# A change to a kernel

A Trainium2 kernel in Tile for eight cores. Each change is traced through the code before it is run; then its result is given, and at the end why.

## The inputs

From the reference program:

~~~python
kernel_name = 'mk_seq_postln_d1_jaxref_r8_093476'
_drawn_inputs = setup_float32
def setup_float32(seed: int=0):
    np.random.seed(seed)
    _w = jnp.asarray
    def _L0_attn_setup():
        import jax, jax.numpy as jnp
        import numpy as np
        HIDDEN = 256
        HEADS = 16
        HEAD_DIM = HIDDEN // HEADS
        NEG = -10000000000.0
        key = jax.random.key(0)
        k1, k2, k3 = jax.random.split(key, 3)
        x = jax.random.normal(k1, (2, 256, HIDDEN), dtype=jnp.float32)
        w_qkv = jax.random.normal(k2, (HIDDEN, 3 * HIDDEN), dtype=jnp.float32) / np.sqrt(HIDDEN)
        w_out = jax.random.normal(k3, (HIDDEN, HIDDEN), dtype=jnp.float32) / np.sqrt(HIDDEN)
        return {'x': x, 'w_qkv': w_qkv, 'w_out': w_out}
    _L0_attn_in = _L0_attn_setup()
    def _L0_ffn_setup():
        import jax, jax.numpy as jnp
        import numpy as np
        NUM_EXPERTS = 32
        TOP_K = 4
        HIDDEN = 256
        INTER = 96
        key = jax.random.key(0)
        k1, k2, k3, k4 = jax.random.split(key, 4)
        hidden_states = jax.random.normal(k1, (4, 64, HIDDEN), dtype=jnp.float32)
        gate = jax.random.normal(k2, (HIDDEN, NUM_EXPERTS), dtype=jnp.float32) * 0.02
        gate_up_proj = jax.random.normal(k3, (NUM_EXPERTS, HIDDEN, 2 * INTER), dtype=jnp.float32) * 0.02
        down_proj = jax.random.normal(k4, (NUM_EXPERTS, INTER, HIDDEN), dtype=jnp.float32) * 0.02
        return {'hidden_states': hidden_states, 'gate': gate, 'gate_up_proj': gate_up_proj, 'down_proj': down_proj}
    _L0_ffn_in = _L0_ffn_setup()
    _d = {'L0_attn_x': _L0_attn_in['x'], 'L0_attn_w_qkv': _L0_attn_in['w_qkv'], 'L0_attn_w_out': _L0_attn_in['w_out'], 'L0_ffn_gate': _L0_ffn_in['gate'], 'L0_ffn_gate_up_proj': _L0_ffn_in['gate_up_proj'], 'L0_ffn_down_proj': _L0_ffn_in['down_proj']}
    _x0 = _d['L0_attn_x']
    _d['L0_attn_x'] = jax.random.normal(jax.random.fold_in(jax.random.key(0), 1), (4, 512, 256), dtype=_x0.dtype)
    del _x0
    return _d
def setup_float32(seed=0):
    import zlib
    import numpy as np
    out = dict(_drawn_inputs(seed))
    spreads = {}
    factors = {'L0_ffn_gate': 8.0, 'L0_ffn_gate_up_proj': 8.0, 'L0_ffn_down_proj': 8.0}
    for name, (base, spread) in spreads.items():
        noise = np.random.default_rng([zlib.crc32(name.encode()), seed]).standard_normal(out[name].shape)
        drawn = base * np.exp(spread * noise) if base else spread * noise
        out[name] = jnp.asarray(drawn.astype(out[name].dtype))
    for name, factor in factors.items():
        out[name] = (out[name] * factor).astype(out[name].dtype)
    return out
def setup_inputs():
    return {k: jnp.asarray(v).astype(jnp.bfloat16) for k, v in setup_float32(0).items()}
~~~

## The kernel

This version passes the check below.

~~~python
import contextlib
import ml_dtypes
import numpy as np
from concourse import bass, mybir
from concourse.masks import make_identity
from concourse.libnrt import (
    PhysicalAddress,
    get_dma_mask_from_physical,
    logical_to_physical_core_id,
)
FP32 = mybir.dt.float32
BF16 = mybir.dt.bfloat16
I32 = mybir.dt.int32
AF = mybir.ActivationFunctionType
ALU = mybir.AluOpType
AX = mybir.AxisListType
SUM_LIMIT = 1e18
def input_shard_spec():
    return {"L0_attn_x": (("core_a", "core_b"), None, None)}
NEG = -1e30
def mask_table():
    r, par, k = np.meshgrid(np.arange(128) % 64, np.arange(2), np.arange(128), indexing="ij")
    return np.where(k <= 2 * r + par, 0.0, NEG).astype(ml_dtypes.bfloat16)
def gather_route(arm):
    rank = arm.logical % 8
    base = arm.logical - rank
    def phys(r):
        return logical_to_physical_core_id(base + r, arm.node_id_4, trn_type="TRN2")
    lead = phys(0)
    masks = [get_dma_mask_from_physical(phys(r), lead) for r in range(8)]
    return rank, PhysicalAddress.from_phys(lead, node_id=arm.node_id_4), masks
def kernel(tc, ins, outs):
    nc = tc.nc
    x_d = ins["L0_attn_x"]
    wqkv_d = ins["L0_attn_w_qkv"]
    wout_d = ins["L0_attn_w_out"]
    gate_d = ins["L0_ffn_gate"]
    gup_d = ins["L0_ffn_gate_up_proj"]
    dwn_d = ins["L0_ffn_down_proj"]
    out = outs[0]
    mask_d = nc.inline_tensor(mask_table())
    with contextlib.ExitStack() as st:
        cp = st.enter_context(tc.sbuf_pool(name="const", bufs=1))
        wk = st.enter_context(tc.sbuf_pool(name="work", bufs=2))
        hp = st.enter_context(tc.sbuf_pool(name="hwork", bufs=8))
        big = st.enter_context(tc.psum_pool(name="big", bufs=3))
        accp = st.enter_context(tc.psum_pool(name="accp", bufs=1))
        miscp = st.enter_context(tc.psum_pool(name="miscp", bufs=1))
        wqkvr = wqkv_d.rearrange("(p c) n -> p c n", c=2)
        xr = x_d[0].rearrange("(t p) h -> p t h", p=128)
        wqk_raw = cp.tile([128, 2, 2, 256], BF16, name="wqk_raw")
        x_sb = cp.tile([128, 4, 256], BF16, name="x_sb")
        wv = cp.tile([128, 2, 256], BF16, name="wv")
        nc.sync.dma_start(out=x_sb[:, 0:2], in_=xr[:, 0:2])
        nc.scalar.dma_start(out=wqk_raw[:, :, 1], in_=wqkvr[:, :, 256:512])
        nc.sync.dma_start(out=wqk_raw[:, :, 0], in_=wqkvr[:, :, 0:256])
        nc.scalar.dma_start(out=x_sb[:, 2:4], in_=xr[:, 2:4])
        masks2 = cp.tile([128, 2, 128], BF16, name="masks2")
        nc.scalar.dma_start(out=masks2[:], in_=mask_d[:, :, :])
        mask = cp.tile([128, 128], BF16, name="mask")
        nc.sync.dma_start(out=wv[:], in_=wqkvr[:, :, 512:768])
        par = nc.sync.partition_id() % 2
        gate = cp.tile([128, 2, 32], BF16, name="gate")
        wout = cp.tile([128, 2, 256], BF16, name="wout")
        x_loc = cp.tile([128, 2, 256], BF16, name="x_loc")
        xq = x_d[0].rearrange("(t i q) h -> q i t h", q=2, i=128)
        wgu = []
        rows = [cp.tile([128, 8, 384], BF16, name=f"rows{q}") for q in range(2)]
        dwn = cp.tile([128, 8, 3, 256], BF16, name="dwn")
        def load_experts(q):
            w = cp.tile([128, 2, 2, 8, 96], BF16, name=f"wgu{q}")
            if q < 2:
                for a in range(2):
                    e0 = 8 * q + 4 * a
                    nc.sync.dma_start(out=rows[q][:, 4 * a:4 * a + 4], in_=gup_d[e0:e0 + 4].rearrange("e (p c) f -> p e (c f)", c=2))
            else:
                for c in range(2):
                    for gu in range(2):
                        nc.sync.dma_start(out=w[:, c, gu],
                                          in_=gup_d[8 * q:8 * q + 8, c::2, 96 * gu:96 * gu + 96].rearrange("e p f -> p e f"))
            wgu.append(w)
            nc.sync.dma_start(
                out=dwn[:, 2 * q:2 * q + 2],
                in_=dwn_d[8 * q:8 * q + 8].rearrange("(g a) (b j) d -> (a b) g j d", a=4, j=3),
            )
        nc.sync.dma_start(out=wout[:], in_=wout_d.rearrange("(p c) n -> p c n", c=2))
        nc.sync.dma_start(out=x_loc[:], in_=xq[bass.ds(par, 1)])
        nc.sync.dma_start(out=gate[:], in_=gate_d.rearrange("(p c) n -> p c n", c=2))
        for q in range(4):
            load_experts(q)
        warm = cp.tile([128, 512], BF16, name="warm")
        ident = cp.tile([128, 128], BF16, name="ident")
        wq = cp.tile([128, 2, 2, 8, 32], BF16, name="wq")
        P_A = cp.tile([128, 16, 256], BF16, name="P_A")
        P_B = cp.tile([128, 16, 512], BF16, name="P_B")
        V = cp.tile([128, 4, 16, 17], BF16, name="V")
        xTh = [cp.tile([128, 2, 256], BF16, name=f"xT{i}") for i in range(2)]
        iota = cp.tile([128, 4, 32], mybir.dt.uint32, name="iota")
        econ = cp.tile([128, 4], FP32, name="econ")
        mhalf = cp.tile([128, 1], FP32, name="mhalf")
        eps = cp.tile([128, 1], FP32, name="eps")
        ones = cp.tile([128, 1], BF16, name="ones")
        e4 = cp.tile([128, 32], BF16, name="e4")
        E128 = cp.tile([128, 32, 32], BF16, name="E128")
        def constants_1():
            nc.vector.memset(warm[:], 0.0)
            make_identity(nc, ident[:])
            nc.vector.memset(wq[:, :, 0, :, 16:32], 0.0)
            nc.gpsimd.memset(wq[:, :, 1, :, 0:16], 0.0)
            for i in range(2):
                nc.vector.memset(xTh[i][:], 0.0)
            gpar = nc.gpsimd.partition_id() % 2
            nc.gpsimd.memset(eps[:], 1e-5)
            nc.gpsimd.memset(ones[:], 1.0)
            nc.gpsimd.memset(econ[:], float(np.e))
            nc.gpsimd.memset(mhalf[:], -0.5)
            nc.gpsimd.memset(V[:, :, :, 16:17], 1.0)
            nc.gpsimd.tensor_copy(out=mask[:, None], in_=masks2[:, bass.ds(gpar, 1), :])
            nc.gpsimd.memset(P_A[:, :, 0:64], 0.0)
            nc.gpsimd.memset(P_B[:, :, 0:64], 0.0)
            nc.gpsimd.iota(iota[:], pattern=[[0, 4], [1, 32]], base=0, channel_multiplier=0)
        def constants_2():
            with nc.allow_low_precision("sums of one entry"):
                nc.vector.reduce_sum(out=e4[:], in_=ident[:].rearrange("p (k e) -> p e k", k=4), axis=AX.X)
            nc.gpsimd.tensor_copy(out=E128[:], in_=e4[:, :, None].to_broadcast([128, 32, 32]))
        def order_rows(q):
            for a in range(2):
                for c in range(2):
                    nc.gpsimd.tensor_copy(
                        out=wgu[q][:, c, :, 4 * a:4 * a + 4, :],
                        in_=rows[q][:, 4 * a:4 * a + 4, 192 * c:192 * c + 192].rearrange("p e (gu f) -> p gu e f", gu=2))
        ppar = nc.tensor.partition_id() % 2
        kT = cp.tile([128, 2, 512], BF16, name="kT")
        qT = cp.tile([128, 2, 2, 256], BF16, name="qT")
        mine = cp.tile([128, 2, 256], BF16, name="mine")
        def keep_warm(ap, n=1):
            for _ in range(n):
                nc.tensor.matmul(ap, lhsT=warm[:, 0:128], rhs=warm[:, 0:ap.free_size()], start=True, stop=True)
        def xh(hf):
            return xTh[hf][:]
        def own(hf, c):
            return xTh[hf][:, c, :].rearrange("p (i q) -> p q i", q=2)[:, bass.ds(ppar, 1), :]
        def transpose_x(hf, n):
            pt = accp.tile([128, 1024], BF16, name="acc")
            if n:
                keep_warm(pt[:].bitcast(FP32), n)
                for i in range(2):
                    for c in range(2):
                        nc.tensor.matmul(pt[:].bitcast(FP32)[:, 0:128], lhsT=warm[:, 0:128], rhs=own(i, c), start=True, stop=True)
            for c in range(2):
                for t in range(2):
                    nc.tensor.transpose(pt[:, 256 * c + 128 * t:256 * c + 128 * t + 128], x_sb[:, 2 * hf + t, c::2], ident[:])
            nc.vector.tensor_copy(out=xh(hf), in_=pt[:, 0:512].rearrange("p (c n) -> p c n", c=2))
        def project_k(hf, G, pk):
            for c in range(2):
                nc.tensor.matmul(pk, lhsT=wqk_raw[:, c, 1, 128 * G:128 * G + 128], rhs=xh(hf)[:, c, :], start=(c == 0), stop=(c == 1))
        def copy_k(hf, G, pk):
            nc.vector.tensor_copy(out=kT[:, G, 256 * hf:256 * hf + 256], in_=pk)
        def project_q(hf, G, pq):
            for e in range(2):
                for c in range(2):
                    nc.tensor.matmul(pq[:, 128 * e:128 * e + 128], lhsT=wq[:, c, e, 4 * G:4 * G + 4, :],
                                     rhs=own(hf, c), start=(c == 0), stop=(c == 1))
        def copy_q(hf, G, pq, copy):
            copy(out=qT[:, :, G, 128 * hf:128 * hf + 128], in_=pq.rearrange("p (e n) -> p e n", e=2))
        def project_kq(hf, G, pp):
            project_k(hf, G, pp[:, 0:256])
            project_q(hf, G, pp[:, 256:512])
            copy_k(hf, G, pp[:, 0:256])
            copy_q(hf, G, pp[:, 256:512], nc.vector.tensor_copy)
        def project_v(kt, pv_):
            for c in range(2):
                nc.tensor.matmul(pv_, lhsT=xh(kt // 2)[:, c, 128 * (kt % 2):128 * (kt % 2) + 128], rhs=wv[:, c, :],
                                 start=(c == 0), stop=(c == 1))
        def copy_v(kt, pv_, copy=nc.vector.tensor_copy):
            n = pv_.free_size() // 256
            copy(out=V[:, kt:kt + n, :, 0:16], in_=pv_.rearrange("p (n h d) -> p n h d", n=n, d=16))
        flags = cp.tile([1, 1], I32, name="flags")
        def check_sums(rc):
            low = wk.tile([128, 16], FP32, name="low")
            rc = rc[:].rearrange("p h o -> p (h o)")
            nc.vector.tensor_scalar(out=low[:], in0=rc, scalar1=1.0 / SUM_LIMIT, scalar2=None, op0=ALU.is_lt)
            yield
            bad = wk.tile([128, 16], BF16, name="bad")
            nc.vector.scalar_tensor_tensor(out=bad[:], in0=rc, scalar=SUM_LIMIT, in1=low[:], op0=ALU.is_gt, op1=ALU.max)
            yield bad
        def raise_flag(bads):
            pf = miscp.tile([1, 16], FP32, name="misc")
            for i, bad in enumerate(bads):
                nc.tensor.matmul(pf[:], lhsT=ones[:], rhs=bad[:], start=(i == 0), stop=(i == len(bads) - 1))
            with nc.allow_low_precision("small counts"):
                nc.vector.reduce_max(out=flags[:], in_=pf[:], axis=AX.X)
        def score(dst, G, j, e, k0, q0, n):
            rows = slice(32 * j, 32 * j + 32)
            nc.tensor.matmul(dst, lhsT=kT[rows, G, k0:k0 + 128], rhs=qT[rows, e, G, q0:q0 + n],
                             start=False, stop=True, tile_position=(32 * j, 0), skip_group_check=True)
        def mask_scores(dst, half=None):
            rows = slice(0, 128) if half is None else slice(64 * half, 64 * half + 64)
            eye = ident[rows, 64 * (half or 0):64 * (half or 0) + 64]
            for _ in range(len(dst.shape) - 2):
                eye = eye[:, None]
            nc.tensor.matmul(dst, lhsT=mask[rows, :],
                             rhs=eye.to_broadcast([rows.stop - rows.start] + list(dst.shape)[1:]),
                             start=True, stop=True, tile_position=(rows.start, 0), skip_group_check=True)
        def score_tile():
            return big.tile([128, 2, 512], FP32, name="big")
        def scores_A(G):
            ps = [score_tile() for _ in range(2)]
            for jp in range(2):
                for jj in range(2):
                    mask_scores(ps[jp][:, jj, 0:384].rearrange("p (e b k) -> p e b k", e=2, k=64)[:, :, 0:2], jj)
            for e in range(2):
                for w0, k0, q0, nq in ((64, 0, 0, 128), (0, 128, 64, 64)):
                    for j in range(4):
                        c0 = 192 * e + w0
                        score(ps[j // 2][:, j % 2, c0:c0 + nq], G, j, e, k0, q0, nq)
            for jp in range(2):
                h0 = 8 * G + 4 * jp
                nc.scalar.activation(out=P_A[:, h0:h0 + 4, 64:256].rearrange("p (jj e) k -> p jj e k", e=2),
                                     in_=ps[jp][:, :, 0:384].rearrange("p b (e k) -> p b e k", e=2), func=AF.Exp, scale=0.25)
        def scores_B(G, e, warm=0):
            ps = [score_tile() for _ in range(2)]
            keep_warm(ps[0][:, 0], warm)
            for jp in range(2):
                for jj in range(2):
                    mask_scores(ps[jp][:, jj, :].rearrange("p (n k) -> p n k", k=64)[:, 0:6:5, :], jj)
            for kt in range(4):
                for j in range(4):
                    nq = 64 if kt == 3 else 128
                    c0 = 0 if kt == 3 else 64 + 128 * kt
                    score(ps[j // 2][:, j % 2, c0:c0 + nq], G, j, e, 128 * kt, 256 - nq, nq)
            for jp in range(2):
                h0 = 8 * G + 4 * jp + e
                nc.scalar.activation(out=P_B[:, h0:h0 + 3:2, 64:512], in_=ps[jp][:, :, 0:448], func=AF.Exp, scale=0.25)
        def head(h):
            return h // 8, h % 8 // 2, h % 2
        def redo_scores(t):
            nk = 4 if t else 2
            q0 = 128 * t
            with tc.sbuf_pool(name=f"fb{t}", bufs=1) as fp:
                mx = fp.tile([128, 16], FP32, name="mx")
                m2 = fp.tile([128, 1], FP32, name="m2")
                sm = fp.tile([128, 256], FP32, name="sm")
                cmask = fp.tile([128, 2, 128], FP32, name="cmask")
                pm = miscp.tile([128, 128], FP32, name="misc")
                nc.tensor.matmul(pm[:], lhsT=ident[:], rhs=mask[:], start=True, stop=True)
                nc.vector.memset(cmask[0:64, 1], NEG)
                nc.vector.memset(cmask[64:128, 0], 0.0)
                for b in range(2):
                    nc.vector.tensor_copy(out=cmask[64 * b:64 * b + 64, b], in_=pm[64 * b:64 * b + 64])
                for h in range(16):
                    G, j, e = head(h)
                    rows = slice(32 * j, 32 * j + 32)
                    ps = miscp.tile([128, 512], FP32, name="misc")
                    nc.tensor.matmul(ps[:, 0:128 * nk], lhsT=qT[rows, e, G, q0:q0 + 128],
                                     rhs=kT[rows, G, 0:128 * nk], start=True, stop=True, tile_position=(32 * j, 0))
                    nc.vector.tensor_tensor(out=sm[:], in0=ps[:, 128 * nk - 256:128 * nk], in1=cmask[:].rearrange("p b k -> p (b k)"), op=ALU.add)
                    nc.vector.reduce_max(out=mx[:, h:h + 1], in_=sm[:], axis=AX.X)
                    if t:
                        nc.vector.reduce_max(out=m2[:], in_=ps[:, 0:256], axis=AX.X)
                        nc.vector.tensor_tensor(out=mx[:, h:h + 1], in0=mx[:, h:h + 1], in1=m2[:], op=ALU.max)
                nm = fp.tile([128, 128], BF16, name="nm")
                nc.vector.memset(nm[:], 0.0)
                nc.vector.tensor_scalar(out=nm[:, 0:16], in0=mx[:], scalar1=-1.0, scalar2=None, op0=ALU.mult)
                pn = miscp.tile([128, 128], BF16, name="misc")
                nc.tensor.transpose(pn[:], nm[:], ident[:])
                nmT = fp.tile([128, 128], BF16, name="nmT")
                nc.vector.tensor_copy(out=nmT[:], in_=pn[:])
                sel = fp.tile([128, 16, 128], BF16, name="sel")
                nc.vector.tensor_copy(out=sel[:], in_=ident[:, 0:16, None].to_broadcast([128, 16, 128]))
                def shifted(dst, h, k0, r0, nq):
                    score(dst, *head(h), k0, q0 + r0, nq)
                    nc.tensor.matmul(dst, lhsT=sel[:, h, :], rhs=nmT[:, r0:r0 + nq], start=False, stop=True, skip_group_check=True)
                for h in range(16):
                    ps = miscp.tile([128, 512], FP32, name="misc")
                    if t:
                        mask_scores(ps[:].rearrange("p (n k) -> p n k", k=64)[:, 0:6:5, :])
                        for kt in range(3):
                            shifted(ps[:, 64 + 128 * kt:192 + 128 * kt], h, 128 * kt, 0, 128)
                        shifted(ps[:, 0:64], h, 384, 64, 64)
                        nc.scalar.activation(out=P_B[:, h, 64:512], in_=ps[:, 0:448], func=AF.Exp, scale=0.25)
                    else:
                        mask_scores(ps[:, 0:128].rearrange("p (n k) -> p n k", k=64))
                        shifted(ps[:, 64:192], h, 0, 0, 128)
                        shifted(ps[:, 0:64], h, 128, 64, 64)
                        nc.scalar.activation(out=P_A[:, h, 64:256], in_=ps[:, 0:192], func=AF.Exp, scale=0.25)
        def pv(t, po, heads):
            P = P_B if t else P_A
            nk = 4 if t else 2
            for h in heads:
                for kt in range(nk):
                    z = 0 if kt == nk - 1 else 128 + 128 * kt
                    nc.tensor.matmul(po[:, h, :], lhsT=P[:, h, z:z + 128], rhs=V[:, kt, h, :],
                                     start=(kt == 0), stop=(kt == nk - 1))
        def reciprocals(po):
            rc = wk.tile([128, 16, 1], FP32, name="rc")
            nc.vector.reciprocal(out=rc[:], in_=po[:, :, 16:17])
            return rc
        def normalise(po, rc):
            at = wk.tile([128, 16, 16], BF16, name="at")
            nc.vector.tensor_tensor(out=at[:], in0=po[:, :, 0:16], in1=rc[:].to_broadcast([128, 16, 16]), op=ALU.mult)
            return at
        def two_transposes(pool, name):
            return pool.tile([128, 2, 128], BF16, name=name)[:]
        def transpose_attn(at, ptr):
            atf = at[:].rearrange("p h d -> p (h d)")
            for c in range(2):
                nc.tensor.transpose(ptr[:, c, :], atf[:, c::2], ident[:])
            aT = wk.tile([128, 2, 128], BF16, name="aT")
            nc.vector.tensor_copy(out=aT[:], in_=ptr)
            return aT
        def out_project(t, aT, py):
            nc.tensor.matmul(py, lhsT=ident[:], rhs=x_loc[:, t, :], start=True, stop=False)
            for c in range(2):
                nc.tensor.matmul(py, lhsT=aT[:, c, :], rhs=wout[:, c, :], start=False, stop=(c == 1))
        def bn(py):
            stt = wk.tile([128, 6], FP32, name="stt")
            nc.vector.bn_stats(out=stt[:], in_=py)
            return stt
        def aggregate(stt):
            mv = wk.tile([128, 2], FP32, name="mv")
            nc.vector.bn_aggr(out=mv[:], in_=stt[:])
            return mv
        def rsqrt_var(mv):
            rs = wk.tile([128, 1], FP32, name="rs")
            ve = wk.tile([128, 1], FP32, name="ve")
            nc.vector.tensor_scalar(out=ve[:], in0=mv[:, 1:2], scalar1=1e-5, scalar2=None, op0=ALU.add)
            nc.gpsimd.tensor_tensor(out=rs[:], in0=ve[:], in1=mhalf[:], op=ALU.pow)
            return rs
        def centre(py, mv):
            c = wk.tile([128, 256], FP32, name="c")
            nc.vector.tensor_scalar(out=c[:], in0=py, scalar1=mv[:, 0:1], scalar2=None, op0=ALU.subtract)
            return c
        def ln(py):
            mv = aggregate(bn(py))
            rs = rsqrt_var(mv)
            return centre(py, mv), rs
        def scale(dst, c, rs):
            nc.vector.tensor_scalar(out=dst, in0=c[:], scalar1=rs[:], scalar2=None, op0=ALU.mult)
        def norm1_hi(hl, c, rs):
            scale(hl[:, 0, :], c, rs)
        def norm1_x(c, rs):
            x1 = wk.tile([128, 256], FP32, name="x1")
            scale(x1[:], c, rs)
            return x1
        def norm1_lo(hl, x1):
            nc.vector.tensor_tensor(out=hl[:, 1, :], in0=x1[:], in1=hl[:, 0, :], op=ALU.subtract)
        def transpose_h(hl, hT, s, ptr):
            for c in range(2):
                nc.tensor.transpose(ptr[:, c, :], hl[:, s, c::2], ident[:])
            nc.vector.tensor_copy(out=hT[:, s], in_=ptr)
        def redo(t, hl, hT):
            redo_scores(t)
            po = miscp.tile([128, 16, 17], FP32, name="misc")
            pv(t, po, range(16))
            aT = transpose_attn(normalise(po, reciprocals(po)), two_transposes(miscp, "misc"))
            py = miscp.tile([128, 256], FP32, name="misc")
            out_project(t, aT, py[:])
            mr = ln(py[:])
            norm1_hi(hl, *mr)
            norm1_lo(hl, norm1_x(*mr))
            for s in range(2):
                transpose_h(hl, hT, s, two_transposes(miscp, "misc"))
        def logits(hT, pool=miscp, name="misc"):
            pl = pool.tile([128, 32], FP32, name=name)
            for s in range(2):
                for c in range(2):
                    nc.tensor.matmul(pl[:], lhsT=hT[:, s, c, :], rhs=gate[:, c, :], start=(s + c == 0), stop=(s + c == 2))
            return pl
        def route_1a(pl):
            mx = wk.tile([128, 8], FP32, name="mx")
            nc.vector.max(out=mx[:], in_=pl[:])
            yield
            dm = wk.tile([128, 4], FP32, name="dm")
            nc.vector.tensor_scalar(out=dm[:], in0=mx[:, 0:4], scalar1=mx[:, 0:1], scalar2=None, op0=ALU.subtract)
            ix = wk.tile([128, 8], mybir.dt.uint32, name="ix")
            nc.vector.max_index(out=ix[:], in_max=mx[:], in_values=pl[:])
            yield dm, ix
        def weigh(dm, ix):
            ex = wk.tile([128, 4], FP32, name="ex")
            nc.gpsimd.tensor_tensor(out=ex[:], in0=econ[:], in1=dm[:], op=ALU.pow)
            oh = wk.tile([128, 4, 32], BF16, name="oh")
            nc.vector.tensor_tensor(out=oh[:], in0=iota[:], in1=ix[:, 0:4, None].to_broadcast([128, 4, 32]), op=ALU.is_equal)
            yield
            sm = wk.tile([128, 1], FP32, name="sm")
            nc.vector.reduce_sum(out=sm[:], in_=ex[:], axis=AX.X)
            yield
            rsm = wk.tile([128, 1], FP32, name="rsm")
            nc.vector.reciprocal(out=rsm[:], in_=sm[:])
            yield
            ow = wk.tile([128, 4, 32], BF16, name="ow")
            nc.vector.scalar_tensor_tensor(out=ow[:], in0=oh[:], scalar=rsm[:], in1=ex[:, :, None].to_broadcast([128, 4, 32]),
                                           op0=ALU.mult, op1=ALU.mult)
            yield ow
        def route_2a(ow):
            ptt = miscp.tile([128, 128], BF16, name="misc")
            nc.tensor.transpose(ptt[:], ow[:].rearrange("p k e -> p (k e)"), ident[:])
            return ptt
        def route_2b(ptt):
            rT = wk.tile([128, 128], BF16, name="rT")
            nc.vector.tensor_copy(out=rT[:], in_=ptt[:])
            return rT
        def route_3(rT, R, hf, pr, copy):
            for eg in range(4):
                nc.tensor.matmul(pr[:, eg, :], lhsT=E128[:, 16 * hf + 4 * eg:16 * hf + 4 * eg + 4, :], rhs=rT[:], start=True, stop=True)
            copy(out=R[:, 4 * hf:4 * hf + 4, :], in_=pr)
        def spread_weights(t, rT):
            R[t] = wk.tile([128, 8, 128], BF16, name="R")
            pr = score_tile()[:].rearrange("p h (g n) -> p h g n", n=128)
            for hf in range(2):
                for eg in range(4):
                    e0 = 16 * hf + 4 * eg
                    nc.tensor.matmul(pr[:, hf, eg, :], lhsT=E128[:, e0:e0 + 4, :], rhs=rT[:], start=True, stop=True)
            for hf in range(2):
                nc.scalar.copy(out=R[t][:, 4 * hf:4 * hf + 4, :], in_=pr[:, hf])
                yield
        def residual(po, hl):
            for s in range(2):
                nc.tensor.matmul(po[:], lhsT=ident[:], rhs=hl[:, s, :], start=(s == 0), stop=False)
        def gate_up_half(hT, eg, gu, pg):
            for j in range(3):
                for c in range(2):
                    w = wgu[eg // 2][:, c, gu, 4 * (eg % 2):4 * (eg % 2) + 4, :].rearrange("p a f -> p (a f)")[:, j::3]
                    nc.tensor.matmul(pg[:, 128 * j:128 * j + 128], lhsT=w, rhs=hT[:, 0, c, :], start=(c == 0), stop=(c == 1))
        def gate_up(hT, eg, up=None):
            pg = score_tile()
            pg = [pg[:, 0], pg[:, 1] if up is None else up]
            for gu in range(2):
                gate_up_half(hT, eg, gu, pg[gu])
                yield pg
        def act_0(pg):
            s = hp.tile([128, 384], BF16, name="s")
            nc.scalar.activation(out=s[:], in_=pg[0][:, 0:384], func=AF.Silu)
            return s
        def act_1(s, pg, pool=False):
            h1 = hp.tile([128, 384], BF16, name="h1")
            eng = nc.gpsimd if pool else nc.vector
            eng.tensor_tensor(out=h1[:], in0=s[:], in1=pg[1][:, 0:384], op=ALU.mult)
            return h1
        def redo_gate_up(hT, eg, h1):
            for gu in range(2):
                pg = miscp.tile([128, 384], FP32, name="misc")
                gate_up_half(hT, eg, gu, pg)
                if gu == 0:
                    nc.scalar.activation(out=h1[:], in_=pg[:], func=AF.Silu)
                else:
                    nc.vector.tensor_tensor(out=h1[:], in0=h1[:], in1=pg[:], op=ALU.mult)
        def act_2(h1, R, eg, pool):
            h2 = hp.tile([128, 3, 128], BF16, name="h2")
            eng = nc.gpsimd if pool else nc.vector
            eng.tensor_tensor(out=h2[:], in0=h1[:].rearrange("p (j n) -> p j n", j=3),
                              in1=R[:, eg:eg + 1, :].to_broadcast([128, 3, 128]), op=ALU.mult)
            return h2
        def down(po, h2, eg, fresh=False):
            for j in range(3):
                nc.tensor.matmul(po[:], lhsT=h2[:, j, :], rhs=dwn[:, eg, j, :], start=(fresh and eg + j == 0), stop=(eg == 7 and j == 2))
        def norm2(y, dst, mv, rs):
            nc.vector.tensor_scalar(out=dst, in0=y, scalar1=mv[:, 0:1], scalar2=rs[:], op0=ALU.subtract, op1=ALU.mult)
        def norm2_last(po):
            mv = aggregate(bn(po[:]))
            rs = wk.tile([128, 1], FP32, name="rs")
            nc.scalar.activation(out=rs[:], in_=mv[:, 1:2], func=AF.Abs_reciprocal_sqrt, bias=eps[:], scale=1.0)
            norm2(po[:], mine[:, 1, :], mv, rs)
        def redo_experts(t, hl, hT, R):
            rT = route_2b(route_2a(list(weigh(*list(route_1a(logits(hT)))[-1]))[-1]))
            for hf in range(2):
                route_3(rT, R, hf, miscp.tile([128, 4, 128], FP32, name="misc")[:], nc.vector.tensor_copy)
            po = accp.tile([128, 256], FP32, name="acc")
            residual(po, hl)
            for eg in range(8):
                h1 = hp.tile([128, 384], BF16, name="h1")
                redo_gate_up(hT, eg, h1)
                down(po, act_2(h1, R, eg, False), eg)
            again = wk.tile([128, 256], BF16, name="again")
            scale(again[:], *ln(po[:]))
            nc.gpsimd.tensor_copy(out=mine[:, t, :], in_=again[:])
        every = cp.tile([128, 2, 8, 256], BF16, name="every")
        tcc = st.enter_context(tc.collective(replica_groups=[list(range(8))], shared_outs=[every[:]], sems=2))
        def send(arm, t):
            rank, lead, masks = gather_route(arm)
            tcc.remote_dma(every[:, t, rank, :], mine[:, t, :], remote_sem=tcc.sems[t],
                           pid=lead.pnc, routing_id=lead.rid, dma_engine_mask=masks[rank])
        def store_rows(t, first, last):
            n, p = divmod(first, 2)
            o = out[:, 256 * t:256 * t + 256, :].rearrange("n (i p) h -> i n p h", p=2)
            if last - first > 1:
                nc.sync.dma_start(out=o[:, n:last // 2].rearrange("i n p h -> i n (p h)"),
                                  in_=every[:, t, first:last, :].rearrange("i (n p) h -> i n (p h)", p=2))
            else:
                nc.sync.dma_start(out=o[:, n, p], in_=every[:, t, first, :] if first else mine[:, t, :])
        def sent(arm, t, first):
            masks = gather_route(arm)[2]
            tcc.wait_inc(tcc.sems[t], sum(m.bit_count() for m in masks[first:]), acquire=[every[:, t]])
        senders = [mybir.EngineType.Pool, mybir.EngineType.SP]
        def gather_first():
            for arm in tc.SwitchCoreId(senders, n=256):
                with tc.If(nc.snap(redo_regs, engines=senders, min_val=0, max_val=256) == 0):
                    send(arm, 0)
                if arm.logical % 8 == 0:
                    sent(arm, 0, 0)
                    store_rows(0, 0, 8)
        def gather_last():
            for arm in tc.SwitchCoreId(senders, n=256):
                lead = arm.logical % 8 == 0
                tcc.rebase()
                if lead:
                    store_rows(1, 0, 1)
                else:
                    send(arm, 1)
                with tc.If(nc.snap(redo_regs, engines=senders, min_val=0, max_val=256) > 0):
                    send(arm, 0)
                if lead:
                    sent(arm, 1, 1)
                    store_rows(1, 2, 8)
                    store_rows(1, 1, 2)
        redo_regs = nc.alloc_registers("redo")
        def load_flag(*engines):
            for e in engines:
                nc.engines[e].reg_load(redo_regs[e], flags[0:1, 0:1])
        R = {}
        def emit():
            constants_1()
            constants_2()
            order_rows(0)
            raw_q = wqk_raw[:, :, 0].rearrange("p c (h e d) -> p c e h d", e=2, d=16)
            transpose_x(0, 2)
            for e in range(2):
                nc.vector.tensor_copy(out=wq[:, :, e, :, 16 * e:16 * e + 16], in_=raw_q[:, :, e])
            k00 = miscp.tile([128, 256], FP32, name="misc")[:]
            q00 = score_tile()[:, 0, 0:256]
            keep_warm(k00, 2)
            project_k(0, 0, k00)
            project_q(0, 0, q00)
            copy_k(0, 0, k00)
            copy_q(0, 0, q00, nc.scalar.copy)
            transpose_x(1, 0)
            k01 = miscp.tile([128, 256], FP32, name="misc")[:]
            project_k(0, 1, k01)
            copy_k(0, 1, k01)
            scores_A(0)
            q01 = accp.tile([128, 256], FP32, name="acc")[:]
            project_q(0, 1, q01)
            copy_q(0, 1, q01, nc.vector.tensor_copy)
            project_kq(1, 0, miscp.tile([128, 512], FP32, name="misc")[:])
            scores_A(1)
            v01 = accp.tile([128, 512], FP32, name="acc")[:]
            for kt in range(2):
                project_v(kt, v01[:, 256 * kt:256 * kt + 256])
            copy_v(0, v01)
            project_kq(1, 1, miscp.tile([128, 512], FP32, name="misc")[:])
            scores_B(0, 0)
            pa = accp.tile([128, 512], FP32, name="acc")
            po_a = pa[:, 0:272].rearrange("p (h d) -> p h d", d=17)
            pv(0, po_a, range(16))
            scores_B(0, 1)
            rc_a = reciprocals(po_a)
            at = normalise(po_a, rc_a)
            v23 = miscp.tile([128, 512], FP32, name="misc")[:]
            aT = transpose_attn(at, pa[:, 272:400].bitcast(BF16).rearrange("p (c n) -> p c n", c=2))
            for kt in range(2):
                project_v(2 + kt, v23[:, 256 * kt:256 * kt + 256])
            copy_v(2, v23[:, 0:256])
            copy_v(3, v23[:, 256:512], nc.scalar.copy)
            py_a = accp.tile([128, 512], FP32, name="acc")
            out_project(0, aT, py_a[:, 0:256])
            scores_B(1, 0)
            hT = {t: wk.tile([128, 2, 2, 128], BF16, name="hT") for t in range(2)}
            hl = {t: wk.tile([128, 2, 256], BF16, name="hl") for t in range(2)}
            ln_a = ln(py_a[:, 0:256])
            order_rows(1)
            norm1_hi(hl[0], *ln_a)
            po_b = miscp.tile([128, 16, 17], FP32, name="misc")
            pv(1, po_b, range(8))
            scores_B(1, 1)
            transpose_h(hl[0], hT[0], 0, py_a[:, 256:384].bitcast(BF16).rearrange("p (c n) -> p c n", c=2))
            pv(1, po_b, range(8, 16, 2))
            pgs, sg, ur, h2, po_acc = {}, {}, {}, {}, {}
            def G(k, between=None, up=None):
                t, eg = divmod(k, 8)
                g = gate_up(hT[t], eg, up)
                pgs[k] = next(g)
                if between:
                    between()
                next(g)
                A(k)
            def A(k):
                sg[k] = (act_0(pgs[k]), pgs[k])
            def C(k):
                s, pg = sg[k]
                u = hp.tile([128, 384], BF16, name="u")
                nc.scalar.copy(out=u[:], in_=pg[1][:, 0:384])
                sg[k] = s, (None, u)
            def H(k, pool=False):
                sg[k] = act_1(*sg[k], pool)
            def S(k, pool=False):
                t, eg = divmod(k, 8)
                h2[k] = act_2(sg[k], R[t], eg, pool)
            def U(k):
                U1(k)
                U2(k)
            def U1(k):
                t, eg = divmod(k, 8)
                s, pg = sg[k]
                ur[k] = hp.tile([128, 3, 128], BF16, name="h1")
                nc.vector.tensor_tensor(out=ur[k][:], in0=pg[1][:, 0:384].rearrange("p (j n) -> p j n", j=3),
                                        in1=R[t][:, eg:eg + 1, :].to_broadcast([128, 3, 128]), op=ALU.mult)
            def U2(k):
                h2[k] = hp.tile([128, 3, 128], BF16, name="h2")
                nc.vector.tensor_tensor(out=h2[k][:], in0=ur[k][:], in1=sg[k][0][:].rearrange("p (j n) -> p j n", j=3), op=ALU.mult)
            def D(k):
                t, eg = divmod(k, 8)
                if eg == 0:
                    po_acc[t] = (miscp if t else accp).tile([128, 256], FP32, name="misc" if t else "acc")
                    if t:
                        residual(po_acc[t], hl[t])
                down(po_acc[t], h2[k], eg, t == 0)
            G(0)
            C(0)
            x1_a = norm1_x(*ln_a)
            norm1_lo(hl[0], x1_a)
            bad_a = list(check_sums(rc_a))[-1]
            def last_pv():
                transpose_h(hl[0], hT[0], 1, two_transposes(accp, "acc"))
                pv(1, po_b, range(9, 16, 2))
            G(1, last_pv)
            C(1)
            rc_b = reciprocals(po_b)
            r_a = route_1a(logits(hT[0], accp, "acc"))
            at = normalise(po_b, rc_b)
            next(r_a)
            r_a = next(r_a)
            aT = {}
            def turn_attn():
                aT[1] = transpose_attn(at, two_transposes(miscp, "misc"))
            G(2, turn_attn)
            C(2)
            r_a = weigh(*r_a)
            next(r_a)
            pb = accp.tile([128, 512], FP32, name="acc")
            py_b = pb[:, 0:256]
            out_project(1, aT[1], py_b)
            G(3)
            C(3)
            H(0)
            stats_b = bn(py_b)
            next(r_a)
            mv_b = aggregate(stats_b)
            next(r_a)
            rs_b = rsqrt_var(mv_b)
            ln_b = centre(py_b, mv_b), rs_b
            ow_a = next(r_a)
            G(4)
            C(4)
            rT_a = {}
            def turn_weights():
                rT_a[0] = route_2a(ow_a)
            G(5, turn_weights)
            C(5)
            norm1_hi(hl[1], *ln_b)
            H(2, True)
            H(3, True)
            rT_a = route_2b(rT_a[0])
            transpose_h(hl[1], hT[1], 0, pb[:, 256:384].bitcast(BF16).rearrange("p (c n) -> p c n", c=2))
            x1_b = norm1_x(*ln_b)
            spread = spread_weights(0, rT_a)
            next(spread)
            norm1_lo(hl[1], x1_b)
            H(1)
            G(8)
            C(8)
            next(spread)
            H(4)
            H(5)
            S(0)
            S(1, True)
            G(9)
            C(9)
            transpose_h(hl[1], hT[1], 1, two_transposes(miscp, "misc"))
            S(2)
            S(3, True)
            D(0)
            H(8)
            D(1)
            r_b = route_1a(logits(hT[1]))
            D(2)
            next(r_b)
            r_b = weigh(*next(r_b))
            next(r_b)
            bad_b = check_sums(rc_b)
            next(bad_b)
            S(4)
            bad_b = next(bad_b)
            G(10)
            C(10)
            D(3)
            S(5)
            D(4)
            next(r_b)
            next(r_b)
            ow_b = next(r_b)
            H(9)
            G(6)
            C(6)
            rT_b = route_2b(route_2a(ow_b))
            D(5)
            H(10)
            spread = spread_weights(1, rT_b)
            next(spread)
            next(spread)
            H(6)
            S(6)
            raise_flag((bad_a, bad_b))
            G(7)
            D(6)
            S(8)
            H(7)
            S(7)
            S(9, True)
            G(11)
            D(8)
            S(10)
            U(11)
            D(7)
            y_a = wk.tile([128, 256], FP32, name="y")
            nc.vector.tensor_tensor(out=y_a[:], in0=po_acc[0][:], in1=x1_a[:], op=ALU.add)
            stats_a = bn(y_a[:])
            G(12)
            mv_a = aggregate(stats_a)
            U1(12)
            rs_a = rsqrt_var(mv_a)
            D(9)
            U2(12)
            G(13)
            U1(13)
            norm2(y_a[:], mine[:, 0, :], mv_a, rs_a)
            load_flag(mybir.EngineType.Pool, mybir.EngineType.SP)
            gather_first()
            D(10)
            G(14, up=accp.tile([128, 512], FP32, name="acc")[:])
            U1(14)
            U2(13)
            G(15, up=score_tile()[:, 0])
            D(11)
            D(12)
            nc.scalar.preload_act_table(AF.Abs_reciprocal_sqrt)
            D(13)
            U1(15)
            U2(14)
            U2(15)
            D(14)
            D(15)
            norm2_last(po_acc[1])
            load_flag(mybir.EngineType.PE, mybir.EngineType.Activation, mybir.EngineType.DVE)
            with tc.If(nc.snap(redo_regs, min_val=0, max_val=256) > 0):
                for t in range(2):
                    redo(t, hl[t], hT[t])
                for t in range(2):
                    redo_experts(t, hl[t], hT[t], R[t])
            gather_last()
        with tc.manual_schedule():
            emit()
~~~

## The check

Each version is built for the chip and then run in the instruction-level simulator with its race detector on. The run must end, and the outputs must be finite and agree with the reference within bounds. A version can fail by a data race, a semaphore race, a deadlock, NaN or inf, wrong values, a read of memory that it has not written, or a refusal by the build. The simulator fills memory that was never written with NaN and refuses most reads of bytes that still belong to an earlier tile. Tile gives a tile its slot at its first write; tiles of one tag take their slots in the order in which the code first writes them, while other ready work may be reordered; a deadlock over slots is found when the kernel is built.

## Change 1, to the kernel above

~~~diff
--- before.py
+++ after.py
@@ -194,21 +194,27 @@
             rows = slice(32 * j, 32 * j + 32)
             nc.tensor.matmul(dst, lhsT=kT[rows, G, k0:k0 + 128], rhs=qT[rows, e, G, q0:q0 + n],
                              start=False, stop=True, tile_position=(32 * j, 0), skip_group_check=True)
-        def mask_scores(dst, half=None):
-            rows = slice(0, 128) if half is None else slice(64 * half, 64 * half + 64)
-            eye = ident[rows, 64 * (half or 0):64 * (half or 0) + 64]
+        def mask_scores(dst, g=None, start=True):
+            rows = slice(0, 128) if g is None else slice(32 * g, 32 * g + 32)
+            eye = ident[rows, 0:64]
+            if g is not None:
+                q = 32 * (g % 2)
+                eye = ident[rows, 32 * g:32 * g + 32]
+                dst = dst[:, :, :, q:q + 32]
             for _ in range(len(dst.shape) - 2):
                 eye = eye[:, None]
             nc.tensor.matmul(dst, lhsT=mask[rows, :],
                              rhs=eye.to_broadcast([rows.stop - rows.start] + list(dst.shape)[1:]),
-                             start=True, stop=True, tile_position=(rows.start, 0), skip_group_check=True)
+                             start=start, stop=True, tile_position=(rows.start, 0), skip_group_check=True)
+        def mask_banks(blocks):
+            for turn in range(2):
+                for b in range(4):
+                    mask_scores(blocks[b], b ^ turn, turn == 0)
         def score_tile():
             return big.tile([128, 2, 512], FP32, name="big")
         def scores_A(G):
             ps = [score_tile() for _ in range(2)]
-            for jp in range(2):
-                for jj in range(2):
-                    mask_scores(ps[jp][:, jj, 0:384].rearrange("p (e b k) -> p e b k", e=2, k=64)[:, :, 0:2], jj)
+            mask_banks([ps[b // 2][:, b % 2, 0:384].rearrange("p (e b k) -> p e b k", e=2, k=64)[:, :, 0:2] for b in range(4)])
             for e in range(2):
                 for w0, k0, q0, nq in ((64, 0, 0, 128), (0, 128, 64, 64)):
                     for j in range(4):
@@ -218,12 +224,9 @@
                 h0 = 8 * G + 4 * jp
                 nc.scalar.activation(out=P_A[:, h0:h0 + 4, 64:256].rearrange("p (jj e) k -> p jj e k", e=2),
                                      in_=ps[jp][:, :, 0:384].rearrange("p b (e k) -> p b e k", e=2), func=AF.Exp, scale=0.25)
-        def scores_B(G, e, warm=0):
+        def scores_B(G, e):
             ps = [score_tile() for _ in range(2)]
-            keep_warm(ps[0][:, 0], warm)
-            for jp in range(2):
-                for jj in range(2):
-                    mask_scores(ps[jp][:, jj, :].rearrange("p (n k) -> p n k", k=64)[:, 0:6:5, :], jj)
+            mask_banks([ps[b // 2][:, b % 2, :].rearrange("p (o n k) -> p o n k", o=1, k=64)[:, :, 0:6:5, :] for b in range(4)])
             for kt in range(4):
                 for j in range(4):
                     nq = 64 if kt == 3 else 128
~~~

### Trace

1. The diff, in order.
   - `mask_scores` takes `g` and `start` in place of `half`. With `g`, it uses 32 rows of `mask` and `ident`, and narrows the last axis of `dst` to 32 columns at `q`.
   - The matmul flag becomes `start=start`, and the tile position becomes `(32*g, 0)`.
   - The new `mask_banks(blocks)` issues eight matmuls over four banks.
   - `scores_A` calls it with four `[128,2,2,64]` views of the two "big" tiles.
   - `scores_B` drops `warm` and its `keep_warm` call, and passes four views with an extra axis `o=1`.

2. Values of a mask piece. For g=3 the rows are 96..127, `eye` is `ident[96:128, 96:128]`, a 32x32 identity, and q = 32*(3%2) = 32. The product at partition k, column 32+i, is `mask[96+i, k]`. `mask_table` depends on the row only through `% 64`, and 96+i mod 64 = 32+i, which is the column's own query index. For g=2, rows 64..95 give indices 0..31 and q=0. For g=0 and g=1 the rows are 0..31 and 32..63 with q=0 and 32. All four agree.

3. Does each bank receive both halves? `b ^ turn` gives, for turn 0, g = 0,1,2,3, and for turn 1, g = 1,0,3,2. Bank 0 takes q=0 then q=32; bank 1 takes 32 then 0; bank 2 takes 0 then 32; bank 3 takes 32 then 0. Every bank is covered once, with no column named twice.

4. Flags. Turn 0 has `start=True`, which by the Trainium skill's PSUM page clears the written-bits of the whole 2 KiB bank over the quadrants written; M is 128, so that is all four. It sets bits only on the addressed columns. Turn 1 has `start=False` on the other 32 columns of each block: their bits are clear, so it overwrites stale data rather than adding. Could a later start in turn 0 wipe a bit? Each bank gets exactly one start, and every one of the four precedes turn 1. `score` then adds on the masked columns and overwrites on the rest, as its `start=False` needs.

5. Shapes in A. `ps[..][:, b%2, 0:384]` viewed as (e=2, b=3, k=64) and cut `[:, :, 0:2]` is `[128,2,2,64]`; the slice gives `[128,2,2,32]`, 128 columns. `eye` gains two axes through `range(4-2)`, becoming `[32,1,1,32]`, broadcast to `[32,2,2,32]`. Masked columns are 0..127 and 192..319. Scores write 64..191 and 0..63 of each 192, so all 384 columns that Exp reads are written.

6. Shapes in B. 512 columns become o=1, n=8, k=64; `0:6:5` picks blocks 0 and 5, giving `[128,1,2,64]`, then `[128,1,2,32]`, 64 columns. `len(dst.shape)` is 4, so `eye` fits `[32,1,2,32]`. The masked ranges are 0..63 (keys 384.., queries from 64) and 320..383 (keys 256.., first 64 queries). These are the former ranges. The axis of size 1 exists because `dst[:, :, :, q:q+32]` needs four dimensions.

7. Other callers. `redo_scores` calls `mask_scores` with three-dimensional views and no `g`. The `g is not None` branch is skipped, `eye` is `ident[0:128, 0:64]`, start stays True and the position is (0,0): identical to the old default. No printed call gives `scores_B` a warm count, and the removed `keep_warm` ran zero times, so no first write or wait left with it.

8. Now the hazard proper: different row tiles writing one bank. The Trainium skill's PSUM page says such writes at the same time collide, and Tile gives PE only queue order. Name the masks M0..M3 (turn 0) and N0..N3 (turn 1). Rows/banks are M0 r0/b0, M1 r1/b1, M2 r2/b2, M3 r3/b3, then N0 r1/b0, N1 r0/b1, N2 r3/b2, N3 r2/b3.

9. Can N0 run beside M0 in bank 0? N0 uses rows 32..63, which M1 occupies, so it follows M1's streaming. The TensorE page states that matmuls start and end in program order, and M0 precedes M1 with the same length (128 columns in A, 64 in B). M0 is therefore finished by M1's end. N1 in b1 follows M1: it starts no earlier than N0, which awaited M1. N2 shares rows with M3, which ends no earlier than M2, the earlier writer of b2. N3 starts after N2, which awaited M3, the earlier writer of b3. All four pairs are separated.

10. The first scores next: S0 r0/b0, S1 r1/b1, S2 r2/b2, S3 r3/b3. S0 shares rows with N1, which ends no earlier than N0, so b0 is free. S1 starts after S0, hence after N1, and b1 is free. S2 shares rows with N3, which ends no earlier than N2. S3 starts after S2, hence after N3. In later rounds each bank stays with its own row tile. The last B round, 64 columns wide, also keeps row and bank together.

11. A stall for a "big" slot could sit at M2, the first write of `ps[1]`. Stalling M2 delays N0 and everything behind it, so it widens the gaps. First-write order is still `ps[0]` then `ps[1]`. Could the build find a cycle? The slot's former readers are activations or copies of earlier tiles, none of which needs a mask of this group.

12. Operands: K=32 at start partitions 0, 32, 64 and 96, the positions `score` already uses with matching `tile_position`. Both operands are bf16 in SBUF, and output stays within one bank. `mask` and `ident` are written by `constants_1` in full before the first `scores_A`; the new slices only narrow old reads.

13. Weighing: values, bits, shapes and slots close on arithmetic. The riskiest new access is N0..N3 writing a bank just written by another row tile. It closes on the interleaving `mask_scores(blocks[b], b ^ turn, turn == 0)` with equal lengths and in-order completion. A stricter detector than that rule is the remaining doubt, so the forecast is a pass.

Verdict before the run: it passes the check (chance of passing: 83 in 100).

### Result

The version failed with a data race.

~~~text
concourse.bass_interp.WorkerRaceCondition: Worker process crashed during simulation: 1 (exit code 1), 2 (exit code 1), 3 (exit code 1), 4 (exit code 1), 5 (exit code 1), 6 (exit code 1), 8 (exit code 1)
Worker 1 raised bass_rust.PsumBankConflict: PSUM bank conflict (core 0): PE WRITE(big_244) and the earlier PE WRITE(big_244) both use PSUM bank 4, partitions 0-31, and nothing orders them: the earlier instruction is PE instruction #50 and engine PE is only synchronized with PE instructions through #28. PSUM collision: two Tensor Engine matmuls from different row tiles (stationary operands at SBUF partitions 0 and 32, tiling mode 32x128) write the same PSUM bank quadrant (partitions 0-127 and 0-127) without ordering. The PE array runs different row tiles of one tiling mode concurrently; on trn2 [cut]
Prior Instruction I-246 :  PE Matmult out=[dt.float32@big_244_set:[[1024, 128], [192, 2], [64, 2], [1, 32]]] in=[dt.bfloat16@ident_156_set:[[128, 32], [0, 2], [0, 2], [1, 32]], dt.bfloat16@mask_122_set:[[128, 32], [1, 128]]] start_tensor_calc=True stop_tensor_calc=True tile_size=(32, 128) tile_position=(0, 0) ldweights=False  layer=timed_kernel
Current Instruction I-250 :  PE Matmult out=[dt.float32@big_244_set+32:[[1024, 128], [192, 2], [64, 2], [1, 32]]] in=[dt.bfloat16@ident_156_set+4128:[[128, 32], [0, 2], [0, 2], [1, 32]], dt.bfloat16@mask_122_set+4096:[[128, 32], [1, 128]]] start_tensor_calc=False stop_tensor_calc=True tile_size=(32, 128) tile_position=(32, 0) ldweights=False  layer=timed_kernel
Prior Instruction Traceback:
File "kernel.py", line 764, in kernel
emit()
File "kernel.py", line 543, in emit
scores_A(0)
File "kernel.py", line 217, in scores_A
mask_banks([ps[b // 2][:, b % 2, 0:384].rearrange("p (e b k) -> p e b k", e=2,
~~~

## Why change 1 failed

Another version passed the same check. Against the failing version (the hunks that bear on the fault; 3 others are left out):

~~~diff
--- before.py
+++ after.py
@@ -19,8 +19,8 @@
     return {"L0_attn_x": (("core_a", "core_b"), None, None)}
 NEG = -1e30
 def mask_table():
-    r, par, k = np.meshgrid(np.arange(128) % 64, np.arange(2), np.arange(128), indexing="ij")
-    return np.where(k <= 2 * r + par, 0.0, NEG).astype(ml_dtypes.bfloat16)
+    m, par, a, k = np.meshgrid(np.arange(128) % 32, np.arange(2), np.arange(2), np.arange(128), indexing="ij")
+    return np.where(k <= 2 * (32 * a + m) + par, 0.0, NEG).astype(ml_dtypes.bfloat16)
 def gather_route(arm):
     rank = arm.logical % 8
     base = arm.logical - rank
@@ -55,9 +55,9 @@
         nc.scalar.dma_start(out=wqk_raw[:, :, 1], in_=wqkvr[:, :, 256:512])
         nc.sync.dma_start(out=wqk_raw[:, :, 0], in_=wqkvr[:, :, 0:256])
         nc.scalar.dma_start(out=x_sb[:, 2:4], in_=xr[:, 2:4])
-        masks2 = cp.tile([128, 2, 128], BF16, name="masks2")
-        nc.scalar.dma_start(out=masks2[:], in_=mask_d[:, :, :])
-        mask = cp.tile([128, 128], BF16, name="mask")
+        masks2 = cp.tile([128, 2, 2, 128], BF16, name="masks2")
+        nc.scalar.dma_start(out=masks2[:], in_=mask_d[:, :, :, :])
+        mask = cp.tile([128, 2, 128], BF16, name="mask")
         nc.sync.dma_start(out=wv[:], in_=wqkvr[:, :, 512:768])
         par = nc.sync.partition_id() % 2
         gate = cp.tile([128, 2, 32], BF16, name="gate")
@@ -194,27 +194,24 @@
             rows = slice(32 * j, 32 * j + 32)
             nc.tensor.matmul(dst, lhsT=kT[rows, G, k0:k0 + 128], rhs=qT[rows, e, G, q0:q0 + n],
                              start=False, stop=True, tile_position=(32 * j, 0), skip_group_check=True)
-        def mask_scores(dst, g=None, start=True):
-            rows = slice(0, 128) if g is None else slice(32 * g, 32 * g + 32)
-            eye = ident[rows, 0:64]
-            if g is not None:
-                q = 32 * (g % 2)
-                eye = ident[rows, 32 * g:32 * g + 32]
-                dst = dst[:, :, :, q:q + 32]
+        def mask_scores(dst, g=None):
+            n = 128 if g is None else 32
+            rows = slice(32 * (g or 0), 32 * (g or 0) + n)
+            eye = ident[rows, rows.start:rows.start + 32]
             for _ in range(len(dst.shape) - 2):
                 eye = eye[:, None]
-            nc.tensor.matmul(dst, lhsT=mask[rows, :],
-                             rhs=eye.to_broadcast([rows.stop - rows.start] + list(dst.shape)[1:]),
-                             start=start, stop=True, tile_position=(rows.start, 0), skip_group_check=True)
+            for a in range(2):
+                d = dst[..., 32 * a:32 * a + 32]
+                nc.tensor.matmul(d, lhsT=mask[rows, a], rhs=eye.to_broadcast([n] + list(d.shape)[1:]),
+                                 start=(a == 0), stop=True, tile_position=(rows.start, 0), skip_group_check=True)
         def mask_banks(blocks):
-            for turn in range(2):
-                for b in range(4):
-                    mask_scores(blocks[b], b ^ turn, turn == 0)
+            for b in range(4):
+                mask_scores(blocks(b // 2, b % 2), b)
         def score_tile():
             return big.tile([128, 2, 512], FP32, name="big")
         def scores_A(G):
             ps = [score_tile() for _ in range(2)]
-            mask_banks([ps[b // 2][:, b % 2, 0:384].rearrange("p (e b k) -> p e b k", e=2, k=64)[:, :, 0:2] for b in range(4)])
+            mask_banks(lambda jp, jj: ps[jp][:, jj, 0:384].rearrange("p (e b k) -> p e b k", e=2, k=64)[:, :, 0:2])
             for e in range(2):
                 for w0, k0, q0, nq in ((64, 0, 0, 128), (0, 128, 64, 64)):
                     for j in range(4):
~~~

The first four masks put row group b into bank b. The second turn, `mask_scores(blocks[b], b ^ turn, turn == 0)`, then puts group 1 into the first bank. The message names this pair: I-246 at `tile_position=(0, 0)` and I-250 at `tile_position=(32, 0)`, four instructions later. Both use tiling mode 32x128, both write `big_244` in bank 4, and they use different columns. Nothing orders them, since PE is synchronized with PE only through #28 and the earlier write is #50.

The rule is in the message and on the Trainium skill's PSUM page: row tiles of one mode run concurrently, may not write one bank quadrant together, and software must order them. Disjoint columns do not help.

The repair gives every mask row both query halves (`32 * a + m`) and keeps both in `mask`'s new axis. `for a in range(2)` then writes both halves from the same `rows`, and `mask_scores(blocks(b // 2, b % 2), b)` matches `score`, where j goes to bank j from rows 32j. Within one group of masks and scores each bank then takes one row tile, so this is a cure.

On a chip the hazard is real, with error 1004 or wrong sums when the writes overlap. Whether this interleaving overlaps is not run and no page settles it.

The trace in hindsight. Step 8 stated the rule, that queue order does not cover different row tiles. Step 9 then argued past it: "N0 uses rows 32..63, which M1 occupies, so it follows M1's streaming". Ordered ends between M0 and M1 say nothing about N0 starting after M0's last write. The TensorE page has the next matmul's fill overlapping the previous one's drain, and an inferred timing is not the synchronization the PSUM page asks for.

Step 10 repeats the error for the first scores: S0 from rows 0 follows N0 from rows 32 in the same bank. That pair is not run, and the passing version does not have it. Step 13 reduced the rule to a "stricter detector".

The list in step 8 already showed the fault: r0/b0, then r1/b0, in one mode with no wait. The original kernel's banks also saw foreign rows, a 64-row mask before a 32-row score, but never two row tiles of one mode within one use of a score tile; that difference likely kept it clear of the check.

To carry over. When a change splits matmuls into smaller row tiles, list the row tile and bank of every write in that tiling mode. Two different row tiles of one tiling mode in one bank quadrant need explicit ordering, and neither disjoint columns nor PE queue order supplies it.
